# A change to a kernel

A Trainium2 kernel in Tile for eight cores. Each change is traced through the code before it is run; then its result is given, and at the end why.

## The inputs

From the reference program:

~~~python
kernel_name = 'mk_xattn_seq_d2_seqx_r2_ea539b'
~~~

The reference program's inputs, by name, type and shape, before any split over the cores:

~~~text
x: bfloat16 [4, 1024, 512]
ctx_768: bfloat16 [4, 1024, 384]
L0_xattn_Wq: bfloat16 [512, 1024]
L0_xattn_Wk: bfloat16 [384, 1024]
L0_xattn_Wv: bfloat16 [384, 1024]
L0_xattn_Wo: bfloat16 [1024, 512]
L0_xattn_bo: bfloat16 [512]
L0_xattn_gamma: bfloat16 [512]
L0_xattn_beta: bfloat16 [512]
L1_xattn_norm_w: bfloat16 [512]
L1_xattn_wq: bfloat16 [512, 512]
L1_xattn_wkv: bfloat16 [384, 1024]
L1_xattn_wout: bfloat16 [512, 512]
~~~

## The kernel

This version passes the check below.

~~~python
import ml_dtypes
import numpy as np
from collections import deque
from contextlib import ExitStack
from concourse import bass, mybir
from concourse.libnrt import PhysicalAddress, logical_to_physical_core_id
from concourse.kernels.custom_comms.operand import get_peer_info
F32 = mybir.dt.float32
BF = mybir.dt.bfloat16
ALU = mybir.AluOpType
ACTF = mybir.ActivationFunctionType
AX = mybir.AxisListType
ET = mybir.EngineType
P = 128
SHIFT = 30.0
RMIN, RMAX = 1e-36, 1e30
GROUPS = [list(range(8))]
def input_shard_spec():
    return {
        "x": (("core_a", "core_b"), "hbm", None),
        "ctx_768": (("core_a", "core_b"), "hbm", None),
    }
def _rope_tables():
    inv_freq = 1.0 / 10000.0 ** (np.arange(0, 32, 2, dtype=np.float32) / 32)
    t = np.arange(1024, dtype=np.float32)
    fr = np.einsum("i,j->ij", t, inv_freq).astype(np.float32)
    c, s = np.cos(fr), np.sin(fr)
    return np.ascontiguousarray(np.concatenate([c, c, -s, s], axis=-1).astype(ml_dtypes.bfloat16))
def _phys(arm, rank):
    base = arm.logical - arm.logical % 8
    phys = logical_to_physical_core_id(base + rank, arm.node_id_4)
    return PhysicalAddress.from_phys(phys, node_id=arm.node_id_4)
def _peer(arm, sender, rank):
    return get_peer_info(sender, _phys(arm, rank))
def kernel(tc, ins, outs):
    nc = tc.nc
    out = outs[0]
    pid = nc.sync.partition_id()
    half = pid % 2
    x_d = ins["x"].rearrange("a t d -> (a t) d")
    ctx_d = ins["ctx_768"].rearrange("a t d -> (a t) d")
    rope = nc.inline_tensor(_rope_tables(), name="rope_tab")
    ident_d = nc.inline_tensor(np.eye(128).astype(ml_dtypes.bfloat16), name="ident_tab")
    with ExitStack() as es:
        sb = es.enter_context(tc.tile_pool(name="sb", bufs=1))
        wk2 = es.enter_context(tc.tile_pool(name="wk2", bufs=2))
        pP = es.enter_context(tc.tile_pool(name="pP", bufs=6))
        psS = es.enter_context(tc.psum_pool(name="psS", bufs=3))
        psA = es.enter_context(tc.psum_pool(name="psA", bufs=1))
        psM = es.enter_context(tc.psum_pool(name="psM", bufs=1))
        mhalf = sb.tile([P, 16], F32, name="mhalf")
        nc.gpsimd.memset(mhalf[:], -0.5)
        ident = sb.tile([P, P], BF, name="ident")
        gb = sb.tile([P, 8], F32, name="gb")
        gam, bet = gb[:, 0:4], gb[:, 4:8]
        nw = sb.tile([P, 4], F32, name="nw")
        bo = sb.tile([P, 512], BF, name="bo")
        x_sb = sb.tile([P, 4, 512], BF, name="x_sb")
        ctx_sb = sb.tile([P, 4, 384], BF, name="ctx_sb")
        wk_sb = sb.tile([P, 3, 1024], BF, name="wk_sb")
        wq_sb = sb.tile([P, 4, 1024], BF, name="wq_sb", tag="wq")
        wv_sb = sb.tile([P, 3, 1024], BF, name="wv_sb")
        wo_sb = sb.tile([P, 8, 512], BF, name="wo_sb")
        w1q_sb = sb.tile([P, 4, 512], BF, name="w1q_sb")
        w1kv_sb = sb.tile([P, 3, 1024], BF, name="w1kv_sb")
        w1o_sb = sb.tile([P, 4, 512], BF, name="w1o_sb")
        rtab = sb.tile([P, 4, 4, 16], BF, name="rtab")
        x_r = x_d[:, :].rearrange("(n p) d -> p n d", p=P)
        ctx_r = ctx_d[:, :].rearrange("(n p) d -> p n d", p=P)
        wk_r = ins["L0_xattn_Wk"].rearrange("(k p) n -> p k n", p=P)
        wq_r = ins["L0_xattn_Wq"].rearrange("(k p) n -> p k n", p=P)
        wv_r = ins["L0_xattn_Wv"].rearrange("(k p) n -> p k n", p=P)
        small = sb.tile([P, 12], BF, name="small")
        nc.sync.dma_start(x_sb[:, 0:2, :], x_r[:, 0:2, :])
        nc.scalar.dma_start(ident[:], ident_d[:, :])
        nc.scalar.dma_start(ctx_sb[:], ctx_r)
        with nc.allow_non_contiguous_dma(reason="small"):
            nc.sync.dma_start(small[:, 0:4], ins["L0_xattn_gamma"].rearrange("(k p) -> p k", p=P))
            nc.sync.dma_start(small[:, 4:8], ins["L0_xattn_beta"].rearrange("(k p) -> p k", p=P))
        nc.sync.dma_start(wk_sb[:, :, 0:256], wk_r[:, :, 0:256])
        nc.scalar.dma_start(wq_sb[:, :, 0:256], wq_r[:, :, 0:256])
        nc.sync.dma_start(wv_sb[:, :, 0:512], wv_r[:, :, 0:512])
        nc.sync.dma_start(wk_sb[:, :, 256:1024], wk_r[:, :, 256:1024])
        nc.sync.dma_start(wq_sb[:, :, 256:1024], wq_r[:, :, 256:1024])
        nc.sync.dma_start(x_sb[:, 2:4, :], x_r[:, 2:4, :])
        nc.sync.dma_start(wv_sb[:, :, 512:1024], wv_r[:, :, 512:1024])
        with nc.allow_non_contiguous_dma(reason="small"):
            nc.sync.dma_start(small[:, 8:12], ins["L1_xattn_norm_w"].rearrange("(k p) -> p k", p=P))
        nc.sync.dma_start(bo[:], ins["L0_xattn_bo"].rearrange("(o n) -> o n", o=1).broadcast_to([P, 512]))
        nc.sync.dma_start(rtab[:].rearrange("p n a b -> p n (a b)"),
                          rope[bass.ds(half * 512, 512), :].rearrange("(n p) c -> p n c", p=P))
        nc.sync.dma_start(w1kv_sb[:], ins["L1_xattn_wkv"].rearrange("(k p) n -> p k n", p=P))
        nc.sync.dma_start(wo_sb[:], ins["L0_xattn_Wo"].rearrange("(k p) n -> p k n", p=P))
        nc.sync.dma_start(w1q_sb[:], ins["L1_xattn_wq"].rearrange("(k p) n -> p k n", p=P))
        nc.sync.dma_start(w1o_sb[:], ins["L1_xattn_wout"].rearrange("(k p) n -> p k n", p=P))
        KN, VN = 4 * 512, 4 * 8 * 65
        ctxT = sb.tile([P, 3, 512], BF, name="ctxT")
        hT = sb.tile([P, 4, 512], BF, name="hT", tag="hT")
        KVo = [sb.tile([P, KN + VN], BF, name=f"KVo{g}") for g in range(2)]
        KVr = [sb.tile([P, KN + VN], BF, name=f"KVr{g}") for g in range(2)]
        QT = sb.tile([P, 8, 512], BF, name="QT")
        part = sb.tile([P, 8, 260], F32, name="part", tag="part")
        cur = {}
        def alloc_o():
            cur["O"] = sb.tile([P, 4, 1024], BF, name="O", tag="O")
            cur["OT"] = sb.tile([P, 8, 512], BF, name="OT", tag="OT")
        alloc_o()
        x1 = sb.tile([P, 4, 512], F32, name="x1")
        K1N, V1N = 4 * 512, 4 * 16 * 33
        KV1o = sb.tile([P, K1N + V1N], BF, name="KV1o")
        KV1r = sb.tile([P, K1N + V1N], BF, name="KV1r")
        Q1T = sb.tile([P, 4, 4, 128], BF, name="Q1T")
        q1n = sb.tile([P, 4, 512], BF, name="q1n")
        k1n = sb.tile([P, 4, 512], BF, name="k1n", tag="k1n")
        rec = sb.tile([P, 128], F32, name="rec")
        R0 = rec[:, 0:64].rearrange("p (h q) -> p h q", q=4)
        R1 = rec[:, 64:128].rearrange("p (q h) -> p q h", q=4)
        okm = sb.tile([P, 128], BF, name="okm")
        ok = sb.tile([P, 2], F32, name="ok")
        okb = sb.tile([P, 2], BF, name="okb")
        okall = sb.tile([P, 8, 2], BF, name="okall")
        okc = sb.tile([P, 1], BF, name="okc")
        ones = sb.tile([P, 1], BF, name="ones")
        nc.vector.memset(ones[:], 1.0)
        count = sb.tile([1, 1], mybir.dt.int32, name="count")
        def kt_ap(t, g, p4):
            return t[g][:, p4 * 512:(p4 + 1) * 512]
        def v_ap(t, g):
            return t[g][:, KN:KN + VN].rearrange("p (k h d) -> p k h d", k=4, d=65)
        def v1_ap(t):
            return t[:, K1N:K1N + V1N].rearrange("p (k h d) -> p k h d", k=4, d=33)
        for g in range(2):
            nc.vector.memset(v_ap(KVo, g)[:, :, :, 64:65], 1.0)
        nc.vector.memset(v1_ap(KV1o)[:, :, :, 32:33], 1.0)
        def ring(name, shape, dt):
            return psS.tile(shape, dt, name=name, tag="S")
        def mbank(name, shape, dt):
            return psM.tile(shape, dt, name=name, tag="M")
        def ecopy(eng, dst, src):
            if eng == "a":
                nc.scalar.copy(dst, src)
            else:
                nc.vector.tensor_copy(dst, src)
        st = sb.tile([P, 4, 6], F32, name="st")
        mv = sb.tile([P, 4, 2], F32, name="mv")
        rstd = sb.tile([P, 4], F32, name="rstd")
        xh = sb.tile([P, 4, 512], BF, name="xh", tag="xh")
        def layernorm(b):
            for n in (2 * b, 2 * b + 1):
                nc.vector.bn_stats(st[:, n, :], x_sb[:, n, :])
                nc.vector.bn_aggr(mv[:, n, :], st[:, n, :])
            sl = slice(2 * b, 2 * b + 2)
            nc.vector.tensor_scalar(rstd[:, sl], mv[:, sl, 1], 1e-5, None, ALU.add)
            nc.gpsimd.tensor_tensor(rstd[:, sl], rstd[:, sl], mhalf[:, 0:2], ALU.pow)
            for n in (2 * b, 2 * b + 1):
                nc.vector.tensor_scalar(xh[:, n, :], x_sb[:, n, :], mv[:, n, 0:1], rstd[:, n:n + 1],
                                        ALU.subtract, ALU.mult)
        man = tc.manual_schedule(engines={ET.PE, ET.Activation, ET.DVE, ET.Pool})
        man.__enter__()
        warm = sb.tile([P, 512], BF, name="warm", tag="raw0")
        nc.vector.memset(warm[:], 0.0)
        wps = ring("warm", [P, 512], F32)
        for _ in range(9):
            nc.tensor.matmul(wps[:], lhsT=warm[:, 0:P], rhs=warm[:], start=True, stop=True)
        layernorm(0)
        nc.gpsimd.tensor_copy(gb[:], small[:, 0:8])
        def t_ctx():
            pa = ring("tp", [P, 1024], BF)
            pb = ring("tp", [P, 512], BF)
            for k in range(3):
                for n in range(4):
                    t, c = (pa, k * 4 + n) if k < 2 else (pb, n)
                    nc.tensor.transpose(t[:, c * P:(c + 1) * P], ctx_sb[:, n, k * P:(k + 1) * P], ident[:])
            nc.scalar.copy(ctxT[:, 0:2, :].rearrange("p k c -> p (k c)"), pa[:])
            nc.scalar.copy(ctxT[:, 2, :], pb[:])
        def h_evac(b, k, src, e):
            o = hT[:, k, b * 256:(b + 1) * 256]
            if e == "a":
                nc.scalar.activation(o, src, ACTF.Identity, bias=bet[:, k:k + 1], scale=gam[:, k:k + 1])
            else:
                nc.vector.tensor_scalar(o, src, gam[:, k:k + 1], bet[:, k:k + 1], ALU.mult, ALU.add)
        def t_h0():
            ps = [ring("tp", [P, 512], BF) for _ in range(2)]
            for n in range(2):
                for k in range(4):
                    nc.tensor.transpose(ps[k % 2][:, (k // 2) * 256 + n * P:(k // 2) * 256 + (n + 1) * P],
                                        xh[:, n, k * P:(k + 1) * P], ident[:])
            for k in range(4):
                h_evac(0, k, ps[k % 2][:, (k // 2) * 256:(k // 2 + 1) * 256], "va"[k % 2])
        def t_h1():
            ps = mbank("tp", [P, 1024], BF)
            for k in range(4):
                for n in range(2):
                    nc.tensor.transpose(ps[:, (k * 2 + n) * P:(k * 2 + n + 1) * P],
                                        xh[:, 2 + n, k * P:(k + 1) * P], ident[:])
            for k in range(4):
                h_evac(1, k, ps[:, k * 256:(k + 1) * 256], "v")
            yield 0
        def q_proj(b, p0, np_, e, al=mbank):
            ps = al("qp", [P, np_, 256], F32)
            for i in range(np_):
                p = p0 + i
                for k in range(4):
                    nc.tensor.matmul(ps[:, i, :], lhsT=wq_sb[:, k, p * P:(p + 1) * P],
                                     rhs=hT[:, k, b * 256:(b + 1) * 256], start=(k == 0), stop=(k == 3))
                if i < np_ - 1:
                    yield 1
            ecopy(e, QT[:, p0:p0 + np_, b * 256:(b + 1) * 256], ps[:])
            yield 0
        def k_proj(p0, np_, e, al=mbank):
            ps = al("kp", [P, np_, 512], F32)
            for i in range(np_):
                p = p0 + i
                for k in range(3):
                    nc.tensor.matmul(ps[:, i, :], lhsT=wk_sb[:, k, p * P:(p + 1) * P],
                                     rhs=ctxT[:, k, :], start=(k == 0), stop=(k == 2))
                if i < np_ - 1:
                    yield 1
            o = (p0 % 4) * 512
            ecopy(e, KVo[p0 // 4][:, o:o + 512 * np_], ps[:].rearrange("p a c -> p (a c)"))
            yield 0
        def v_proj(kt0, g, e):
            ps = ring("vp", [P, 2, 512], F32)
            for i in range(2):
                kt = kt0 + i
                for k in range(3):
                    nc.tensor.matmul(ps[:, i, :], lhsT=ctxT[:, k, kt * P:(kt + 1) * P],
                                     rhs=wv_sb[:, k, g * 512:(g + 1) * 512], start=(k == 0), stop=(k == 2))
            ecopy(e, v_ap(KVo, g)[:, kt0:kt0 + 2, :, 0:64], ps[:].rearrange("p a (h d) -> p a h d", d=64))
            yield 0
        def ot_tr(b, g, al=mbank):
            ps = al("otp", [P, 4, 256], BF)
            for i in range(4):
                p = 4 * g + i
                for n in range(2):
                    nc.tensor.transpose(ps[:, i, n * P:(n + 1) * P], cur["O"][:, 2 * b + n, p * P:(p + 1) * P], ident[:])
            nc.vector.tensor_copy(cur["OT"][:, 4 * g:4 * g + 4, b * 256:(b + 1) * 256], ps[:])
            yield 0
        rst = sb.tile([P, 4, 6], F32, name="rst")
        rmv = sb.tile([P, 4, 2], F32, name="rmv")
        rr = sb.tile([P, 4], F32, name="rr")
        xn = sb.tile([P, 4, 512], BF, name="xn", tag="xh")
        xnT = sb.tile([P, 4, 512], BF, name="xnT")
        def wo_proj(q):
            ps = mbank("wo", [P, 512], F32)
            for p in range(8):
                nc.tensor.matmul(ps[:], lhsT=cur["OT"][:, p, q * P:(q + 1) * P], rhs=wo_sb[:, p, :],
                                 start=(p == 0), stop=(p == 7))
                if p % 2 and p < 7:
                    yield 1
            nc.vector.scalar_tensor_tensor(x1[:, q, :], ps[:], 0.125, x1[:, q, :], ALU.mult, ALU.add)
            def post():
                nc.vector.bn_stats(rst[:, q, :], x1[:, q, :])
                nc.vector.bn_aggr(rmv[:, q, :], rst[:, q, :])
                yield 1
                nc.vector.scalar_tensor_tensor(rr[:, q:q + 1], rmv[:, q, 0:1], rmv[:, q, 0:1], rmv[:, q, 1:2],
                                               ALU.mult, ALU.add)
                nc.vector.tensor_scalar(rr[:, q:q + 1], rr[:, q:q + 1], 1e-5, None, ALU.add)
                nc.gpsimd.tensor_tensor(rr[:, q:q + 1], rr[:, q:q + 1], mhalf[:, 0:1], ALU.pow)
                yield 2
                nc.vector.tensor_scalar(xn[:, q, :], x1[:, q, :], rr[:, q:q + 1], None, ALU.mult)
            vq.append([0, post(), ("xn", q)])
            yield 0
        def xn_tr(q, al=mbank):
            ps = al("tp", [P, 512], BF)
            for k in range(4):
                nc.tensor.transpose(ps[:, k * P:(k + 1) * P], xn[:, q, k * P:(k + 1) * P], ident[:])
            nc.vector.tensor_copy(xnT[:, :, q * P:(q + 1) * P], ps[:].rearrange("p (k c) -> p k c", k=4))
            yield 0
        done = set()
        vq = deque()
        def rope_norm(raw, tab, write, qscale):
            t1 = wk2.tile([P, 512], BF, name="t1", tag="t1")
            t2 = wk2.tile([P, 512], BF, name="t2", tag="t2")
            ss = wk2.tile([P, 16], F32, name="ss", tag="ss")
            rnb = wk2.tile([P, 16], BF, name="rnb", tag="rnb")
            r4 = raw[:].rearrange("p (h a d) -> p h a d", a=2, d=16)
            o4 = t2[:].rearrange("p (h a d) -> p h a d", a=2, d=16)
            cosb = tab[:, 0:2, :].rearrange("p a d -> p (a d)").unsqueeze(1).broadcast_to([P, 16, 32])
            nsb = tab[:, 2, :].unsqueeze(1).broadcast_to([P, 16, 16])
            psb = tab[:, 3, :].unsqueeze(1).broadcast_to([P, 16, 16])
            nc.vector.tensor_tensor(t1[:].rearrange("p (h d) -> p h d", d=32),
                                    raw[:].rearrange("p (h d) -> p h d", d=32), cosb, ALU.mult)
            nc.vector.tensor_tensor(o4[:, :, 0, :], r4[:, :, 1, :], nsb, ALU.mult)
            nc.vector.tensor_tensor(o4[:, :, 1, :], r4[:, :, 0, :], psb, ALU.mult)
            yield 1
            nc.vector.tensor_tensor(t1[:], t1[:], t2[:], ALU.add)
            nc.vector.tensor_tensor(t2[:], t1[:], t1[:], ALU.mult)
            yield 1
            nc.vector.tensor_reduce(ss[:], t2[:].rearrange("p (h d) -> p h d", d=32), AX.X, ALU.add)
            nc.vector.tensor_scalar(ss[:], ss[:], 1e-24, qscale, ALU.max, ALU.mult)
            nc.gpsimd.tensor_tensor(rnb[:], ss[:], mhalf[:], ALU.pow)
            yield 4
            write(t1, rnb)
        def k1_proj(kt, e):
            ps = ring("k1p", [P, 512], F32)
            for k in range(3):
                nc.tensor.matmul(ps[:], lhsT=ctxT[:, k, kt * P:(kt + 1) * P], rhs=w1kv_sb[:, k, 0:512],
                                 start=(k == 0), stop=(k == 2))
            def wr(t1, rnb):
                nc.vector.tensor_tensor(k1n[:, kt, :].rearrange("p (h d) -> p h d", d=32),
                                        t1[:].rearrange("p (h d) -> p h d", d=32),
                                        rnb[:].unsqueeze(2).broadcast_to([P, 16, 32]), ALU.mult)
            kv = wk2.tile([P, 512], BF, name="raw", tag="raw")
            ecopy(e, kv[:], ps[:])
            vq.append([0, rope_norm(kv, rtab[:, kt], wr, 1.0), ("k1", kt)])
            yield 0
        def v1_proj(kt, e):
            ps = mbank("v1p", [P, 512], F32)
            for k in range(3):
                nc.tensor.matmul(ps[:], lhsT=ctxT[:, k, kt * P:(kt + 1) * P], rhs=w1kv_sb[:, k, 512:1024],
                                 start=(k == 0), stop=(k == 2))
            ecopy(e, v1_ap(KV1o)[:, kt, :, 0:32], ps[:].rearrange("p (h d) -> p h d", d=32))
            yield 0
        def k1_tr(kt):
            ps = mbank("k1t", [P, 4, P], BF)
            for t in range(4):
                nc.tensor.transpose(ps[:, t, :], k1n[:, kt, t * P:(t + 1) * P], ident[:])
            nc.vector.tensor_copy(KV1o[:, 0:K1N].rearrange("p (t c) -> p t c", t=4)[:, :, kt * P:(kt + 1) * P], ps[:])
            yield 0
        def q1_proj(q):
            ps = mbank("q1p", [P, 512], F32)
            for k in range(4):
                nc.tensor.matmul(ps[:], lhsT=xnT[:, k, q * P:(q + 1) * P], rhs=w1q_sb[:, k, :],
                                 start=(k == 0), stop=(k == 3))
                if k == 1:
                    yield 1
            def wr(t1, rnb):
                nc.vector.tensor_tensor(q1n[:, q, :].rearrange("p (h d) -> p h d", d=32),
                                        t1[:].rearrange("p (h d) -> p h d", d=32),
                                        rnb[:].unsqueeze(2).broadcast_to([P, 16, 32]), ALU.mult)
            raw = wk2.tile([P, 512], BF, name="raw", tag="raw")
            nc.vector.tensor_copy(raw[:], ps[:])
            vq.append([0, rope_norm(raw, rtab[:, q], wr, 1.0 / 32.0), ("q1", q)])
            yield 0
        def q1_tr(q, al=mbank):
            ps = al("q1tp", [P, 4, 128], BF)
            for t in range(4):
                nc.tensor.transpose(ps[:, t, :], q1n[:, q, t * P:(t + 1) * P], ident[:])
            nc.vector.tensor_copy(Q1T[:, q], ps[:])
            yield 0
        O1 = sb.tile([P, 4, 512], BF, name="O1", tag="k1n")
        O1T = sb.tile([P, 4, 512], BF, name="O1T")
        yb = sb.tile([P, 4, 512], BF, name="yb")
        evs = {}
        def o1_tr(q, al=mbank):
            ps = al("o1t", [P, 512], BF)
            for k in range(4):
                nc.tensor.transpose(ps[:, k * P:(k + 1) * P], O1[:, q, k * P:(k + 1) * P], ident[:])
            nc.vector.tensor_copy(O1T[:, :, q * P:(q + 1) * P], ps[:].rearrange("p (k c) -> p k c", k=4))
            yield 0
        def w1o_proj(q):
            ps = mbank("w1o", [P, 512], F32)
            for k in range(4):
                nc.tensor.matmul(ps[:], lhsT=O1T[:, k, q * P:(q + 1) * P], rhs=w1o_sb[:, k, :],
                                 start=(k == 0), stop=(k == 3))
                if k == 1:
                    yield 1
            nc.vector.tensor_tensor(yb[:, q, :], ps[:], x1[:, q, :], ALU.add)
            yield 0
        def check(c, i):
            nc.vector.tensor_scalar(okm[:, c], rec[:, c], RMIN, None, ALU.is_ge)
            nc.vector.scalar_tensor_tensor(okm[:, c], rec[:, c], RMAX, okm[:, c], ALU.is_le, ALU.mult)
            nc.vector.tensor_reduce(ok[:, i:i + 1], okm[:, c], AX.X, ALU.min)
        def share_flags():
            nc.vector.tensor_tensor(okb[:], ok[:, 0:1].broadcast_to([P, 2]), ok[:, 1:2].broadcast_to([P, 2]), ALU.min)
            with tc.collective(replica_groups=GROUPS, shared_outs=[okall[:]], sems=1, stream="flags") as cc:
                inc = cc.remote_dma_broadcast_einops(okall[:], okb[:], remote_sem=cc.sems[0], repeat="R p f -> S p R f")
                cc.wait_inc(cc.sems[0], inc, acquire=[okall[:]])
        def count_flags():
            nc.vector.tensor_reduce(okc[:], okall[:].rearrange("p r f -> p (r f)"), AX.X, ALU.min)
            ps = psA.tile([1, 1], F32, name="cnt", tag="acc")
            nc.tensor.matmul(ps[:], lhsT=okc[:], rhs=ones[:], start=True, stop=True)
            nc.vector.tensor_copy(count[:], ps[:])
        last = {}
        def last_part(u, tr):
            for k in (2 * u, 2 * u + 1):
                nc.tensor.transpose(tr[:, (k % 2) * P:(k % 2 + 1) * P], O1[:, 3, k * P:(k + 1) * P], ident[:])
            nc.vector.tensor_copy(O1T[:, 2 * u:2 * u + 2, 384:512], tr[:].rearrange("p (k c) -> p k c", k=2))
        def last_mm(u, c):
            for k in (2 * u, 2 * u + 1):
                nc.tensor.matmul(last["ps"][:, c], lhsT=O1T[:, k, 384:512], rhs=w1o_sb[:, k, c],
                                 start=(u == 0 and k == 0 and c.start == 0), stop=(k == 3), skip_group_check=True)
        halves = slice(0, 256), slice(256, 512)
        def last_head():
            last_part(0, ring("o1t", [P, 256], BF))
            last["ps"] = mbank("w1o", [P, 512], F32)
            last_mm(0, slice(0, 512))
        def last_tail():
            last_part(1, ring("o1t", [P, 256], BF))
            check(slice(112, 128), 1)
            share_flags()
            for c in halves:
                last_mm(1, c)
                nc.vector.tensor_tensor(yb[:, 3, c], last["ps"][:, c], x1[:, 3, c], ALU.add)
            send_out(3, halves)
        o5 = out.rearrange("b (h n p) d -> (b h) n p d", h=2, p=P)
        evs = {}
        def out_buf(q):
            evs[q] = sb.tile([P, 7, 512], BF, name=f"ev{q}", tag=("wq", "part", "OT", "O")[q])
        def send_out(q, parts=(slice(0, 512),), name="out"):
            out_buf(q)
            ev = evs[q]
            with tc.collective(replica_groups=GROUPS, shared_outs=[ev[:, :, c] for c in parts], sems=len(parts),
                               stream=f"{name}{q}") as cc:
                for arm in tc.SwitchCoreId([ET.Pool, ET.SP], n=128):
                    r = arm.logical % 8
                    pr = _peer(arm, arm.pa, 0) if r else None
                    if not r:
                        cc.wait_entry_barrier(synchronizes=[])
                        inc = sum(bin(_peer(arm, _phys(arm, k), 0).peer_dma_mask).count("1") for k in range(1, 8))
                    for c, sem in zip(parts, cc.sems):
                        if r:
                            cc.remote_dma(ev[:, r - 1, c], yb[:, q, c], remote_sem=sem, pid=pr.peer_pid,
                                          routing_id=pr.peer_routing_id, dma_engine_mask=pr.peer_dma_mask)
                        else:
                            nc.sync.dma_start(o5[0, q, :, c], yb[:, q, c])
                            cc.wait_inc(sem, inc, acquire=[ev[:, :, c]])
                            nc.sync.dma_start(o5[1:8, q, :, c].rearrange("r p d -> p r d"), ev[:, :, c])
        def pair_send(pieces, name):
            with tc.collective(replica_groups=GROUPS, shared_outs=[d[:] for d, _ in pieces],
                               sems=len(pieces), stream=name) as cc:
                for arm in tc.SwitchCoreId([ET.Pool], n=128):
                    pr = _peer(arm, arm.pa, (arm.logical % 8) ^ 1)
                    for (d, s), sem in zip(pieces, cc.sems):
                        cc.remote_dma(d[:], s[:], remote_sem=sem, pid=pr.peer_pid, routing_id=pr.peer_routing_id,
                                      dma_engine_mask=pr.peer_dma_mask)
                        cc.wait_inc(sem, bin(pr.peer_dma_mask).count("1"), acquire=[d[:]])
        def send_kv(g):
            pair_send([(KVr[g], KVo[g])], f"kv{g}")
        def send_kv1():
            pair_send([(KV1r, KV1o)], "l1")
        chunks = []
        def unit(kind, b, u, ks):
            chunks.extend((kind, b, u, k) for k in ks)
        for p in range(8):
            unit("A", 0, p, range(2))
        for p in range(8):
            unit("B", 0, p, range(2, 4))
        for c in "C0 C1 C2 C3 C4 C5 D00 C6 C7 D01 D10 D11 D20 D21 D30 D31".split():
            if c[0] == "C":
                unit("C", 1, int(c[1]), range(4))
            else:
                unit("D", int(c[1]), int(c[2]), range(8))
        n = len(chunks)
        ends = {i for i in range(n) if i + 1 == n or chunks[i][:3] != chunks[i + 1][:3]}
        st_S, st_P, acc = {}, {}, {}
        def src0(kt):
            return (KVo, kt) if kt < 4 else (KVr, kt - 4)
        def src1(kt):
            return (KV1o, kt) if kt < 4 else (KV1r, kt - 4)
        def S(i):
            kind, b, u, kk = chunks[i]
            s = psS.tile([P, 2, 512], F32, name="S", tag="S")
            for j in range(2):
                T, kt = src0(2 * kk + j)
                for h in range(2):
                    r = slice(64 * h, 64 * h + 64)
                    nc.tensor.matmul(s[:, h, j * 256:(j + 1) * 256],
                                     lhsT=kt_ap(T, u // 4, u % 4)[r, kt * P:(kt + 1) * P],
                                     rhs=QT[r, u, b * 256:(b + 1) * 256], start=True, stop=True,
                                     skip_group_check=True)
            st_S[i] = s
        def S1(i):
            _, b, u, kk = chunks[i]
            s = [psS.tile([P, 2, 512], F32, name="S", tag="S") for _ in range(2)]
            for j in range(2):
                T, kt = src1(kk + j)
                for tt in range(2):
                    c = (2 * u + tt) * 512 + kt * P
                    o = j * 256 + tt * P
                    for g in range(4):
                        r = slice(32 * g, 32 * g + 32)
                        nc.tensor.matmul(s[g // 2][:, g % 2, o:o + P], lhsT=T[r, c:c + P], rhs=Q1T[r, b, 2 * u + tt, :],
                                         start=True, stop=True, skip_group_check=True)
            st_S[i], st_S[i + 1] = s
        def E(i):
            kind = chunks[i][0]
            pt = pP.tile([P, 2, 512], BF, name="Pt", tag="Pt")
            nc.scalar.activation(pt[:], st_S.pop(i)[:], ACTF.Exp, bias=(0.0 if kind == "D" else -SHIFT))
            st_P[i] = pt
        def A(i):
            kind, b, u, kk = chunks[i]
            pt = st_P.pop(i)
            if kind != "D":
                first, last = kk == (2 if kind == "B" else 0), kk == (1 if kind == "A" else 3)
                if first:
                    acc[0] = psA.tile([P, 512], F32, name="acc", tag="acc")
                a = acc[0]
                for j in range(2):
                    T, kt = src0(2 * kk + j)
                    for h in range(2):
                        for q in range(2):
                            o = (h * 2 + q) * 65
                            nc.tensor.matmul(a[:, o:o + 65],
                                             lhsT=pt[:, h, j * 256 + q * P:j * 256 + (q + 1) * P],
                                             rhs=v_ap(T, u // 4)[:, kt, 2 * (u % 4) + h, :],
                                             start=(first and j == 0 and h == 0 and q == 0),
                                             stop=(last and j == 1), skip_group_check=True)
                if last:
                    if kind == "A":
                        nc.vector.tensor_copy(part[:, u, :], a[:, 0:260])
                        return
                    t = a
                    if kind == "B":
                        t = wk2.tile([P, 260], F32, name="tot", tag="tot")
                        nc.vector.tensor_tensor(t[:], a[:, 0:260], part[:, u, :], ALU.add)
                    tv = t[:, 0:260].rearrange("p (h q d) -> p h q d", h=2, d=65)
                    rc = R0[:, 2 * u:2 * u + 2, 2 * b:2 * b + 2]
                    nc.vector.reciprocal(rc, tv[:, :, :, 64])
                    nc.vector.tensor_tensor(
                        cur["O"][:, 2 * b:2 * b + 2, u * P:(u + 1) * P].rearrange("p q (h d) -> p h q d", h=2),
                        tv[:, :, :, 0:64], rc.unsqueeze(3).broadcast_to([P, 2, 2, 64]), ALU.mult)
            else:
                if kk == 0:
                    acc[0] = psA.tile([P, 512], F32, name="acc", tag="acc")
                a = acc[0]
                for j in range(2):
                    T, kt = src1(kk - kk % 2 + j)
                    for tt in range(2):
                        for h in range(2):
                            i, c = 4 * tt + 2 * (kk % 2) + h, j * 256 + tt * P
                            nc.tensor.matmul(a[:, i * 33:(i + 1) * 33], lhsT=pt[:, h, c:c + P],
                                             rhs=v1_ap(T)[:, kt, 8 * u + i, :],
                                             start=(kk == 0 and j + tt + h == 0), stop=(kk >= 6 and j == 1),
                                             skip_group_check=True)
                if kk == 7:
                    tv = a[:, 0:264].rearrange("p (h d) -> p h d", d=33)
                    rc = R1[:, b, 8 * u:8 * u + 8]
                    nc.vector.reciprocal(rc, tv[:, :, 32])
                    nc.vector.tensor_tensor(
                        O1[:, b, u * 256:(u + 1) * 256].rearrange("p (h d) -> p h d", d=32),
                        tv[:, :, 0:32], rc.unsqueeze(2).broadcast_to([P, 8, 32]), ALU.mult)
        def run(g):
            if g is not None:
                for _ in g:
                    pass
        def x1_init(q):
            nc.gpsimd.tensor_tensor(x1[:, q, :], x_sb[:, q, :], bo[:], ALU.add)
        def w1q_scale(k):
            nc.gpsimd.tensor_scalar(w1q_sb[:, k, :], w1q_sb[:, k, :], nw[:, k:k + 1], 0.0, ALU.mult, ALU.add)
        def nw_cast():
            nc.gpsimd.tensor_copy(nw[:], small[:, 8:12])
        slots = {}
        def at(slot, fn, *a, step=0, q=1):
            slots.setdefault(slot, []).append((fn, a, step, q))
        at(0, v_proj, 2, 0, "a", q=0)
        at(0, k_proj, 2, 1, "v")
        at(0, q_proj, 0, 2, 2, "v", ring, q=0)
        at(1, layernorm, 1)
        at(2, k_proj, 3, 1, "v")
        at(3, v_proj, 0, 1, "a", q=0)
        at(3, nw_cast)
        at(4, k_proj, 4, 1, "v")
        at(4, q_proj, 0, 4, 2, "v", ring, q=0)
        at(4, send_kv, 0)
        at(6, k_proj, 5, 1, "v")
        at(7, v_proj, 2, 1, "a", q=0)
        at(8, k_proj, 6, 1, "v")
        at(8, q_proj, 0, 6, 2, "v", ring, q=0)
        at(10, k_proj, 7, 1, "v")
        at(11, t_h1)
        at(12, k1_proj, 0, "v", q=0)
        at(13, send_kv, 1)
        at(15, v1_proj, 0, "a")
        at(16, k1_proj, 1, "v", q=0)
        at(18, v1_proj, 1, "a")
        at(20, k1_proj, 2, "v", q=0)
        at(22, k1_tr, 0)
        at(23, q_proj, 1, 0, 2, "a", ring, q=0)
        at(25, k1_proj, 3, "v", q=0)
        at(26, v1_proj, 2, "a")
        at(28, k1_tr, 1)
        at(30, ot_tr, 0, 0)
        at(31, v1_proj, 3, "a")
        at(33, ot_tr, 0, 1)
        at(34, wo_proj, 0, step=1)
        at(31, q_proj, 1, 2, 2, "a", ring, q=0)
        at(38, k1_tr, 2)
        at(41, q_proj, 1, 4, 2, "a", ring, q=0)
        at(42, k1_tr, 3)
        at(42, send_kv1)
        at(43, xn_tr, 0)
        at(44, q1_proj, 0, step=1)
        at(49, ot_tr, 1, 0)
        at(53, q_proj, 1, 6, 2, "a", ring, q=0)
        at(53, q1_tr, 0)
        at(57, wo_proj, 1, step=1)
        at(66, xn_tr, 1)
        at(67, q1_proj, 1, step=1)
        at(73, ot_tr, 1, 1)
        at(74, wo_proj, 2, step=1)
        at(77, q1_tr, 1)
        at(81, o1_tr, 0)
        at(82, xn_tr, 2)
        at(83, q1_proj, 2, step=1)
        at(85, wo_proj, 3, step=1)
        at(89, w1o_proj, 0, step=1)
        at(91, send_out, 0)
        at(92, q1_tr, 2)
        at(94, xn_tr, 3)
        at(95, q1_proj, 3, step=1)
        at(98, o1_tr, 1)
        at(100, w1o_proj, 1, step=2)
        at(103, send_out, 1)
        at(106, q1_tr, 3)
        at(113, o1_tr, 2)
        at(115, w1o_proj, 2, step=2)
        at(118, send_out, 2)
        at(119, check, slice(0, 112), 0)
        at(121, last_head)
        for i in range(4):
            at((13, 18, 22, 26)[i], x1_init, i)
            at(29 + 2 * i, w1q_scale, i)
        needs = {k1_tr: "k1", q1_tr: "q1", xn_tr: "xn"}
        queues = deque(), deque()
        def bg(slot):
            for fn, a, step, q in slots.pop(slot, ()):
                queues[q].append([fn, a, step, slot])
            for run_q in queues:
                while run_q and run_q[0][3] <= slot:
                    it = run_q[0]
                    if it[0] in needs and (needs[it[0]], it[1][0]) not in done:
                        break
                    if it[0] is not None:
                        it[1], it[0] = it[0](*it[1]), None
                    while it[1] is not None and next(it[1], 0):
                        if it[2]:
                            it[3] = slot + it[2]
                            break
                    else:
                        run_q.popleft()
            j = slot + 1
            if slot % 2 == 0 and j in ends:
                return
            for job in vq:
                if job[0] <= slot:
                    w = next(job[1], 0)
                    job[0] = slot + w
                    if not w:
                        vq.remove(job)
                        done.add(job[2])
                    break
        def exact_head(lhsT, ks, vs, d, o):
            s = ring("xs", [P, 1024], F32)
            for i, k in enumerate(ks):
                nc.tensor.matmul(s[:, i * 512:(i + 1) * 512], lhsT=lhsT, rhs=k, start=True, stop=True)
            nmx = wk2.tile([P, 1], F32, name="nmx", tag="nmx")
            den = wk2.tile([P, 1], F32, name="den", tag="den")
            nc.vector.tensor_reduce(nmx[:], s[:], AX.X, ALU.max, negate=True)
            pe = pP.tile([P, 1024], BF, name="pe", tag="Pt")
            nc.scalar.activation(pe[:], s[:], ACTF.Exp, bias=nmx[:], accum_out=den[:])
            nc.vector.reciprocal(den[:], den[:])
            tp = ring("xt", [P, 1024], BF)
            for k in range(8):
                nc.tensor.transpose(tp[:, k * P:(k + 1) * P], pe[:, k * P:(k + 1) * P], ident[:])
            pt = pP.tile([P, 1024], BF, name="pet", tag="Pt")
            nc.vector.tensor_copy(pt[:], tp[:])
            a = psA.tile([P, 64], F32, name="xa", tag="acc")
            for k in range(8):
                nc.tensor.matmul(a[:, 0:d], lhsT=pt[:, k * P:(k + 1) * P], rhs=vs[k], start=(k == 0), stop=(k == 7))
            nc.vector.tensor_scalar(o, a[:, 0:d], den[:], None, ALU.mult)
        def exact():
            def flush():
                while vq:
                    job = vq.popleft()
                    for _ in job[1]:
                        pass
            alloc_o()
            for q in range(4):
                nc.vector.tensor_tensor(x1[:, q, :], x_sb[:, q, :], bo[:], ALU.add)
                for h in range(16):
                    u, r = h // 2, slice(64 * (h % 2), 64 * (h % 2) + 64)
                    exact_head(QT[r, u, q * P:(q + 1) * P], [kt_ap(T, u // 4, u % 4)[r, :] for T in (KVo, KVr)],
                               [v_ap(T, u // 4)[:, k, h % 8, 0:64] for T in (KVo, KVr) for k in range(4)], 64,
                               cur["O"][:, q, h * 64:(h + 1) * 64])
            for b in range(2):
                for g in range(2):
                    run(ot_tr(b, g))
            for q in range(4):
                run(wo_proj(q))
                flush()
                run(xn_tr(q))
                run(q1_proj(q))
                flush()
                run(q1_tr(q))
                for h in range(16):
                    t, r = h // 4, slice(32 * (h % 4), 32 * (h % 4) + 32)
                    exact_head(Q1T[r, q, t, :], [T[r, t * 512:(t + 1) * 512] for T in (KV1o, KV1r)],
                               [v1_ap(T)[:, k, h, 0:32] for T in (KV1o, KV1r) for k in range(4)], 32,
                               O1[:, q, h * 32:(h + 1) * 32])
                run(o1_tr(q))
                run(w1o_proj(q))
            for q in range(4):
                send_out(q, name="exact")
        t_ctx()
        t_h0()
        run(k_proj(0, 1, "a"))
        run(q_proj(0, 0, 1, "v", ring))
        S(0)
        E(0)
        S(1)
        E(1)
        run(k_proj(1, 1, "a"))
        run(q_proj(0, 1, 1, "v", ring))
        run(v_proj(0, 0, "v"))
        nper = n // 2
        for m in range(nper):
            j = 2 * m + 2
            if j < n and chunks[j][0] == "D":
                S1(j)
                E(j)
                E(j + 1)
            elif j < n:
                for j in (j, j + 1):
                    S(j)
                    E(j)
            bg(2 * m)
            for j in (2 * m, 2 * m + 1):
                A(j)
            bg(2 * m + 1)
        assert not slots and not any(queues) and not vq
        last_tail()
        count_flags()
        with tc.If(nc.values_load(count[0:1, 0:1], min_val=0, max_val=P) < P):
            exact()
        man.__exit__(None, None, None)
~~~

## The check

Each version is built for the chip and then run in the instruction-level simulator with its race detector on. The run must end, and the outputs must be finite and agree with the reference within bounds. A version can fail by a data race, a semaphore race, a deadlock, NaN or inf, wrong values, a read of memory that it has not written, or a refusal by the build. The simulator fills memory that was never written with NaN and refuses most reads of bytes that still belong to an earlier tile. Tile gives a tile its slot at its first write; tiles of one tag take their slots in the order in which the code first writes them, while other ready work may be reordered; a deadlock over slots is found when the kernel is built.

## Change 1, to the kernel above

~~~diff
--- before.py
+++ after.py
@@ -99,7 +99,7 @@
         KVo = [sb.tile([P, KN + VN], BF, name=f"KVo{g}") for g in range(2)]
         KVr = [sb.tile([P, KN + VN], BF, name=f"KVr{g}") for g in range(2)]
         QT = sb.tile([P, 8, 512], BF, name="QT")
-        part = sb.tile([P, 8, 260], F32, name="part", tag="part")
+        part = [sb.tile([P, 8, 260], F32, name="part0", tag="part"), sb.tile([P, 4, 260], F32, name="part1")]
         cur = {}
         def alloc_o():
             cur["O"] = sb.tile([P, 4, 1024], BF, name="O", tag="O")
@@ -257,9 +257,9 @@
                                                ALU.mult, ALU.add)
                 nc.vector.tensor_scalar(rr[:, q:q + 1], rr[:, q:q + 1], 1e-5, None, ALU.add)
                 nc.gpsimd.tensor_tensor(rr[:, q:q + 1], rr[:, q:q + 1], mhalf[:, 0:1], ALU.pow)
+                nc.gpsimd.tensor_scalar(xn[:, q, :], x1[:, q, :], rr[:, q:q + 1], 0.0, ALU.mult, ALU.add)
                 yield 2
-                nc.vector.tensor_scalar(xn[:, q, :], x1[:, q, :], rr[:, q:q + 1], None, ALU.mult)
-            vq.append([0, post(), ("xn", q)])
+            vq.appendleft([0, post(), ("xn", q)])
             yield 0
         def xn_tr(q, al=mbank):
             ps = al("tp", [P, 512], BF)
@@ -269,7 +269,7 @@
             yield 0
         done = set()
         vq = deque()
-        def rope_norm(raw, tab, write, qscale):
+        def rope_norm(raw, tab, dst, qscale, eng, gap, wait):
             t1 = wk2.tile([P, 512], BF, name="t1", tag="t1")
             t2 = wk2.tile([P, 512], BF, name="t2", tag="t2")
             ss = wk2.tile([P, 16], F32, name="ss", tag="ss")
@@ -279,31 +279,28 @@
             cosb = tab[:, 0:2, :].rearrange("p a d -> p (a d)").unsqueeze(1).broadcast_to([P, 16, 32])
             nsb = tab[:, 2, :].unsqueeze(1).broadcast_to([P, 16, 16])
             psb = tab[:, 3, :].unsqueeze(1).broadcast_to([P, 16, 16])
-            nc.vector.tensor_tensor(t1[:].rearrange("p (h d) -> p h d", d=32),
-                                    raw[:].rearrange("p (h d) -> p h d", d=32), cosb, ALU.mult)
+            eng.tensor_tensor(t1[:].rearrange("p (h d) -> p h d", d=32),
+                              raw[:].rearrange("p (h d) -> p h d", d=32), cosb, ALU.mult)
             nc.vector.tensor_tensor(o4[:, :, 0, :], r4[:, :, 1, :], nsb, ALU.mult)
             nc.vector.tensor_tensor(o4[:, :, 1, :], r4[:, :, 0, :], psb, ALU.mult)
-            yield 1
+            yield gap
             nc.vector.tensor_tensor(t1[:], t1[:], t2[:], ALU.add)
             nc.vector.tensor_tensor(t2[:], t1[:], t1[:], ALU.mult)
             yield 1
             nc.vector.tensor_reduce(ss[:], t2[:].rearrange("p (h d) -> p h d", d=32), AX.X, ALU.add)
             nc.vector.tensor_scalar(ss[:], ss[:], 1e-24, qscale, ALU.max, ALU.mult)
             nc.gpsimd.tensor_tensor(rnb[:], ss[:], mhalf[:], ALU.pow)
-            yield 4
-            write(t1, rnb)
+            nc.gpsimd.tensor_tensor(dst.rearrange("p (h d) -> p h d", d=32), t1[:].rearrange("p (h d) -> p h d", d=32),
+                                    rnb[:].unsqueeze(2).broadcast_to([P, 16, 32]), ALU.mult)
+            yield wait
         def k1_proj(kt, e):
             ps = ring("k1p", [P, 512], F32)
             for k in range(3):
                 nc.tensor.matmul(ps[:], lhsT=ctxT[:, k, kt * P:(kt + 1) * P], rhs=w1kv_sb[:, k, 0:512],
                                  start=(k == 0), stop=(k == 2))
-            def wr(t1, rnb):
-                nc.vector.tensor_tensor(k1n[:, kt, :].rearrange("p (h d) -> p h d", d=32),
-                                        t1[:].rearrange("p (h d) -> p h d", d=32),
-                                        rnb[:].unsqueeze(2).broadcast_to([P, 16, 32]), ALU.mult)
             kv = wk2.tile([P, 512], BF, name="raw", tag="raw")
             ecopy(e, kv[:], ps[:])
-            vq.append([0, rope_norm(kv, rtab[:, kt], wr, 1.0), ("k1", kt)])
+            vq.append([0, rope_norm(kv, rtab[:, kt], k1n[:, kt, :], 1.0, nc.gpsimd, 2, 5), ("k1", kt)])
             yield 0
         def v1_proj(kt, e):
             ps = mbank("v1p", [P, 512], F32)
@@ -325,13 +322,9 @@
                                  start=(k == 0), stop=(k == 3))
                 if k == 1:
                     yield 1
-            def wr(t1, rnb):
-                nc.vector.tensor_tensor(q1n[:, q, :].rearrange("p (h d) -> p h d", d=32),
-                                        t1[:].rearrange("p (h d) -> p h d", d=32),
-                                        rnb[:].unsqueeze(2).broadcast_to([P, 16, 32]), ALU.mult)
             raw = wk2.tile([P, 512], BF, name="raw", tag="raw")
             nc.vector.tensor_copy(raw[:], ps[:])
-            vq.append([0, rope_norm(raw, rtab[:, q], wr, 1.0 / 32.0), ("q1", q)])
+            vq.appendleft([0, rope_norm(raw, rtab[:, q], q1n[:, q, :], 1.0 / 32.0, nc.vector, 1, 4), ("q1", q)])
             yield 0
         def q1_tr(q, al=mbank):
             ps = al("q1tp", [P, 4, 128], BF)
@@ -431,17 +424,10 @@
         def send_kv1():
             pair_send([(KV1r, KV1o)], "l1")
         chunks = []
-        def unit(kind, b, u, ks):
-            chunks.extend((kind, b, u, k) for k in ks)
-        for p in range(8):
-            unit("A", 0, p, range(2))
-        for p in range(8):
-            unit("B", 0, p, range(2, 4))
-        for c in "C0 C1 C2 C3 C4 C5 D00 C6 C7 D01 D10 D11 D20 D21 D30 D31".split():
-            if c[0] == "C":
-                unit("C", 1, int(c[1]), range(4))
-            else:
-                unit("D", int(c[1]), int(c[2]), range(8))
+        keys = {"A": range(2), "B": range(2, 4), "C": range(4), "D": range(8)}
+        for c in ("A00 A01 A02 A03 A10 A04 A11 A05 A12 A06 A13 A07 B00 B01 B02 B03 B04 B05 B06 B07 B10 B11 B12 B13 "
+                  "C14 C15 C16 C17 D00 D01 D10 D11 D20 D21 D30 D31").split():
+            chunks.extend((c[0], int(c[1]), int(c[2]), k) for k in keys[c[0]])
         n = len(chunks)
         ends = {i for i in range(n) if i + 1 == n or chunks[i][:3] != chunks[i + 1][:3]}
         st_S, st_P, acc = {}, {}, {}
@@ -499,12 +485,12 @@
                                              stop=(last and j == 1), skip_group_check=True)
                 if last:
                     if kind == "A":
-                        nc.vector.tensor_copy(part[:, u, :], a[:, 0:260])
+                        nc.vector.tensor_copy(part[b][:, u, :], a[:, 0:260])
                         return
                     t = a
                     if kind == "B":
                         t = wk2.tile([P, 260], F32, name="tot", tag="tot")
-                        nc.vector.tensor_tensor(t[:], a[:, 0:260], part[:, u, :], ALU.add)
+                        nc.vector.tensor_tensor(t[:], a[:, 0:260], part[b][:, u, :], ALU.add)
                     tv = t[:, 0:260].rearrange("p (h q d) -> p h q d", h=2, d=65)
                     rc = R0[:, 2 * u:2 * u + 2, 2 * b:2 * b + 2]
                     nc.vector.reciprocal(rc, tv[:, :, :, 64])
@@ -549,54 +535,54 @@
         at(0, q_proj, 0, 2, 2, "v", ring, q=0)
         at(1, layernorm, 1)
         at(2, k_proj, 3, 1, "v")
-        at(3, v_proj, 0, 1, "a", q=0)
         at(3, nw_cast)
-        at(4, k_proj, 4, 1, "v")
-        at(4, q_proj, 0, 4, 2, "v", ring, q=0)
-        at(4, send_kv, 0)
-        at(6, k_proj, 5, 1, "v")
-        at(7, v_proj, 2, 1, "a", q=0)
-        at(8, k_proj, 6, 1, "v")
-        at(8, q_proj, 0, 6, 2, "v", ring, q=0)
-        at(10, k_proj, 7, 1, "v")
-        at(11, t_h1)
-        at(12, k1_proj, 0, "v", q=0)
-        at(13, send_kv, 1)
-        at(15, v1_proj, 0, "a")
-        at(16, k1_proj, 1, "v", q=0)
-        at(18, v1_proj, 1, "a")
-        at(20, k1_proj, 2, "v", q=0)
-        at(22, k1_tr, 0)
-        at(23, q_proj, 1, 0, 2, "a", ring, q=0)
-        at(25, k1_proj, 3, "v", q=0)
-        at(26, v1_proj, 2, "a")
-        at(28, k1_tr, 1)
-        at(30, ot_tr, 0, 0)
-        at(31, v1_proj, 3, "a")
-        at(33, ot_tr, 0, 1)
-        at(34, wo_proj, 0, step=1)
-        at(31, q_proj, 1, 2, 2, "a", ring, q=0)
+        at(3, send_kv, 0)
+        at(4, t_h1)
+        at(5, q_proj, 1, 0, 2, "a", ring, q=0)
+        at(6, k_proj, 4, 1, "v")
+        at(7, q_proj, 0, 4, 2, "v", ring, q=0)
+        at(8, v_proj, 0, 1, "a", q=0)
+        at(10, v_proj, 2, 1, "a", q=0)
+        at(10, k_proj, 5, 1, "v")
+        at(12, k_proj, 6, 1, "v")
+        at(13, q_proj, 1, 2, 2, "a", ring, q=0)
+        at(14, q_proj, 0, 6, 2, "v", ring, q=0)
+        at(16, k_proj, 7, 1, "v")
+        at(17, send_kv, 1)
+        at(15, k1_proj, 0, "v", q=0)
+        at(18, v1_proj, 0, "a")
+        at(20, k1_proj, 1, "v", q=0)
+        at(23, v1_proj, 1, "a")
+        at(24, k1_proj, 2, "v", q=0)
+        at(26, k1_tr, 0)
+        at(27, v1_proj, 2, "a")
+        at(29, k1_proj, 3, "v", q=0)
+        at(32, v1_proj, 3, "a")
+        at(33, k1_tr, 1)
+        at(34, ot_tr, 0, 0)
+        at(36, q_proj, 1, 4, 2, "a", ring, q=0)
         at(38, k1_tr, 2)
-        at(41, q_proj, 1, 4, 2, "a", ring, q=0)
-        at(42, k1_tr, 3)
-        at(42, send_kv1)
-        at(43, xn_tr, 0)
-        at(44, q1_proj, 0, step=1)
-        at(49, ot_tr, 1, 0)
-        at(53, q_proj, 1, 6, 2, "a", ring, q=0)
-        at(53, q1_tr, 0)
-        at(57, wo_proj, 1, step=1)
-        at(66, xn_tr, 1)
+        at(41, ot_tr, 0, 1)
+        at(42, wo_proj, 0, step=1)
+        at(46, k1_tr, 3)
+        at(46, send_kv1)
+        at(49, q_proj, 1, 6, 2, "a", ring, q=0)
+        at(50, xn_tr, 0)
+        at(51, q1_proj, 0, step=1)
+        at(54, wo_proj, 1, step=1)
+        at(61, q1_tr, 0)
+        at(62, ot_tr, 1, 0)
+        at(64, xn_tr, 1)
+        at(65, ot_tr, 1, 1)
         at(67, q1_proj, 1, step=1)
-        at(73, ot_tr, 1, 1)
-        at(74, wo_proj, 2, step=1)
+        at(71, wo_proj, 2, step=1)
         at(77, q1_tr, 1)
-        at(81, o1_tr, 0)
-        at(82, xn_tr, 2)
-        at(83, q1_proj, 2, step=1)
-        at(85, wo_proj, 3, step=1)
-        at(89, w1o_proj, 0, step=1)
-        at(91, send_out, 0)
+        at(80, xn_tr, 2)
+        at(81, q1_proj, 2, step=1)
+        at(83, o1_tr, 0)
+        at(84, wo_proj, 3, step=1)
+        at(88, w1o_proj, 0, step=1)
+        at(90, send_out, 0)
         at(92, q1_tr, 2)
         at(94, xn_tr, 3)
         at(95, q1_proj, 3, step=1)
@@ -610,8 +596,8 @@
         at(119, check, slice(0, 112), 0)
         at(121, last_head)
         for i in range(4):
-            at((13, 18, 22, 26)[i], x1_init, i)
-            at(29 + 2 * i, w1q_scale, i)
+            at(8 + i, x1_init, i)
+            at(13 + i, w1q_scale, i)
         needs = {k1_tr: "k1", q1_tr: "q1", xn_tr: "xn"}
         queues = deque(), deque()
         def bg(slot):
@@ -633,14 +619,14 @@
             j = slot + 1
             if slot % 2 == 0 and j in ends:
                 return
-            for job in vq:
+            for job in list(vq):
                 if job[0] <= slot:
                     w = next(job[1], 0)
-                    job[0] = slot + w
-                    if not w:
-                        vq.remove(job)
-                        done.add(job[2])
-                    break
+                    if w:
+                        job[0] = slot + w
+                        break
+                    vq.remove(job)
+                    done.add(job[2])
         def exact_head(lhsT, ks, vs, d, o):
             s = ring("xs", [P, 1024], F32)
             for i, k in enumerate(ks):
~~~

### Trace

1. The hunks, in order.
   - `part` becomes a list: `part0` (tag `part`, 8320 B) and a new `part1` (4·260·4 = 4160 B).
   - `post()`: the `xn` multiply moves from DVE to Pool, before `yield 2`; the job goes in by `appendleft`.
   - `rope_norm`: takes `dst, eng, gap, wait`; the first multiply is on `eng`, the last on Pool, before `yield wait`.
   - `k1_proj` and `q1_proj`: lose `wr`; q1 uses `appendleft`.
   - Chunk list: reordered, with A and B units for b=1, u=0..3.
   - `A()`: uses `part[b]`.
   - Slot table: moved up to slot 92; `x1_init` at 8..11, `w1q_scale` at 13..16.
   - `bg`: a finished job no longer ends the pass over `vq`.

2. Space. Large tiles, in bytes: weights 8192+6144+6144+8192+4096+6144+4096 = 43008. KVo and KVr take 33024, KV1o and KV1r 16640. x_sb, ctx_sb, bo, ctxT, hT and QT take 23552. part0, O, OT and x1 take 32896. Q1T, q1n, k1n, xh, xnT, O1T and yb take 28672. pP is 12288, wk2 about 8430, and the rest about 3000. That is about 201500; with `part1`, about 205700. The Trainium skill's SBUF page leaves about 208 KiB usable, so about 7 KB remain. Does `part1` share the slot of `part0`? It has its own name and no tag; the `KVo{g}` tiles are formed the same way and are live together at bufs=1, so names separate them.

3. Chunk indices. A00 0, A01 2, A02 4, A03 6, A10 8, A04 10, A11 12, A05 14, A12 16, A06 18, A13 20, A07 22; B00..B07 24..38, B10..B13 40..46; C14..C17 48, 52, 56, 60; D00 64 to D31 120. Total 24+24+16+64 = 128. `S(j)` for j=2m+2 comes before `bg(2m)`, so a unit starting at i needs its operands from slots up to i-3.

4. Q and K before their first reads.
   - A02 (limit 1): k 2 and q 2,3 at slot 0. A03 (3): k 3 at 2.
   - A10 (5): `q_proj(1,0,2)` at 5, from `t_h1` at 4, from `layernorm(1)` at 1. Exactly on the limit.
   - A04 (7): k 4 at 6, q 4,5 at 7. A05 (11): k 5 at 10.
   - A12 (13): `q_proj(1,2,2)` at 13. A06 (15): k 6 at 12, q 6,7 at 14. A07 (19): k 7 at 16.
   - C14 (45): q at 36. C16 (53): q at 49.
   Step 0 items run to completion in their slot, and nothing blocks queue 0. Every read follows its writer in the code.

5. V. `A(0)` and `A(1)` come after `bg(0)`, which has `v_proj(2,0)`. A04 is first to use g=1: `A(10)` and `A(11)` follow `bg(10)`, with v halves at 8 and 10. That closes. `send_kv(0)` at slot 3 finds k 0..3 (last at slot 2) and v of g=0. `send_kv(1)` at 17 finds k 7 (16) and v (8, 10). The first KVr reads are S(24) and S(32), later in the code.

6. Can Pool, blocked in a `send_kv` wait, stop a peer through DVE? The k1 job now makes DVE wait for Pool's `t1`. Slot 15's Pool multiply stands before `send_kv(1)`; later jobs stand after it. The peer's send needs `KVo[1]`, whose last writer is at slot 16, and everything before that on DVE waits only on earlier Pool work. All eight cores run the same order with each send before its wait, so every wait points backwards. No cycle.

7. `vq` by hand. Up to slot 46 every even slot returns early, since j is in `ends`.
   - k1(0): steps at 15, 17, 19, ready at 24. k1(1): 21, 23. At 25 k1(0) finishes and k1(1) takes step 3. k1(2): 27, 29. At 31 k1(1) finishes and k1(2) takes step 3. k1(3): 33, 35, 37. k1(2) is done at 37, k1(3) at 43.
   - `k1_tr` at 26, 33, 38, 46: each is after its `done` mark. `send_kv1` at 46 follows all four and `v1_proj(3)` at 32.
   - `raw`, `t1`, `t2`, `ss`, `rnb` have two slots each. Does a third `raw` meet an unread one? Each is read in its job's first step before the next projection (15/20, 21/24, 27/29, 33). At most two are live, with the last use earlier in the code.

8. Later jobs. `wo_proj(0)` runs 42..45; post steps 45, 47, done 49; `xn_tr(0)` 50; `q1_proj(0)` 51, 52; rope 52, 53, 55, ready 59. At 57 post(1) enters in front and takes slot 59, so q1(0) finishes at 60. `q1_tr(0)` at 61. D00 needs slots up to 61: exactly met. q1(1): 68, 69, 71, done 76; `q1_tr(1)` 77, D10's limit is 77: met. q1(2): 82, 83, 84, done 89; `q1_tr` 92, limit 93. q1(3): 96, 97, 98, done 103; `q1_tr` 106, limit 109. `vq` ends empty, so the `not vq` of the assertion holds.

9. O and outputs. `ot_tr(0,0)` at 34 is after A(31), `ot_tr(0,1)` at 41 after A(39), `ot_tr(1,0)` at 62 after A(47), `ot_tr(1,1)` at 65 after A(63). `wo_proj(2)` at 71 follows. `w1o_proj(0)` at 88 follows `wo_proj(3)`, done at 87, and `o1_tr(0)` at 83. R0 is filled by B for b=0 and b=1 u 0..3, and by C for u 4..7, so `check` reads written bytes in R0.

10. Shared tags. `part0` is last read at A(39); `ev1` comes at slot 103. `wq` is last read at 49; `ev0` at 90. `xh` is last read at slot 4, before `xn` at about 47. `k1n` is last read at 46, before `O1` at A(71). For PSUM, the `M` bank's users are all in queue 1, first in first out, so a yielding `wo_proj` keeps others out. Ring tiles are drained by their own copies or `E`. One `acc` is open at a time.

11. Operands. The new Pool instructions touch only SBUF tiles (`x1`, `xn`, `rr`, `raw`, `rtab`, `t1`, `rnb`, `k1n`, `q1n`), never PSUM. `tensor_scalar` has the form of `w1q_scale`. Pool into Pool (`rr` to `xn`, `rnb` to `dst`) stays within the same partitions, hence the same Q7 core, and Tile orders it. Values are the same product. `exact()` drains jobs through `flush`, with the new generators working unchanged. `x1_init` at 8 and `w1q_scale` at 13 only wait longer for their DMAs, and `nw_cast` is at 3.

12. Weighing. No fault was found. The riskiest access is `S1(64)` reading `Q1T[:, 0]`, closed by `at(61, q1_tr, 0)` with q1(0) done at slot 60. Next is the Pool-to-DVE coupling around the sends, closed by step 6. The forecast is a pass.

Verdict before the run: it passes the check (chance of passing: 87 in 100).

### Result

The version passed the check.

## Why change 1 passed

A near version read memory that it had not written, or went out of bounds:

~~~text
concourse.bass_interp.WorkerFailure: Worker process crashed during simulation: 1 (exit code 1), 2 (exit code 1), 3 (exit code 1), 4 (exit code 1), 5 (exit code 1), 6 (exit code 1), 7 (exit code 1), 8 (exit code 1)
Worker 1 raised RuntimeError: Attempt to read data for sbuf tensor Q1T_164 (id: 36) accessed memory that's uninitialized
(The other workers' errors are in this exception's `raised`, and on stderr.)
~~~

From that version to this one (the hunks that bear on the fault; 3 others are left out):

~~~diff
--- before.py
+++ after.py
@@ -258,7 +258,7 @@
                 nc.vector.tensor_scalar(rr[:, q:q + 1], rr[:, q:q + 1], 1e-5, None, ALU.add)
                 nc.gpsimd.tensor_tensor(rr[:, q:q + 1], rr[:, q:q + 1], mhalf[:, 0:1], ALU.pow)
+                nc.gpsimd.tensor_scalar(xn[:, q, :], x1[:, q, :], rr[:, q:q + 1], 0.0, ALU.mult, ALU.add)
                 yield 2
-                nc.vector.tensor_scalar(xn[:, q, :], x1[:, q, :], rr[:, q:q + 1], None, ALU.mult)
-            vq.append([0, post(), ("xn", q)])
+            vq.appendleft([0, post(), ("xn", q)])
             yield 0
         def xn_tr(q, al=mbank):
@@ -298,11 +299,7 @@
                 nc.tensor.matmul(ps[:], lhsT=ctxT[:, k, kt * P:(kt + 1) * P], rhs=w1kv_sb[:, k, 0:512],
                                  start=(k == 0), stop=(k == 2))
-            def wr(t1, rnb):
-                nc.vector.tensor_tensor(k1n[:, kt, :].rearrange("p (h d) -> p h d", d=32),
-                                        t1[:].rearrange("p (h d) -> p h d", d=32),
-                                        rnb[:].unsqueeze(2).broadcast_to([P, 16, 32]), ALU.mult)
             kv = wk2.tile([P, 512], BF, name="raw", tag="raw")
             ecopy(e, kv[:], ps[:])
-            vq.append([0, rope_norm(kv, rtab[:, kt], wr, 1.0, 8), ("k1", kt)])
+            vq.append([0, rope_norm(kv, rtab[:, kt], k1n[:, kt, :], 1.0, nc.gpsimd, 2, 5), ("k1", kt)])
             yield 0
         def v1_proj(kt, e):
@@ -326,11 +323,7 @@
                 if k == 1:
                     yield 1
-            def wr(t1, rnb):
-                nc.vector.tensor_tensor(q1n[:, q, :].rearrange("p (h d) -> p h d", d=32),
-                                        t1[:].rearrange("p (h d) -> p h d", d=32),
-                                        rnb[:].unsqueeze(2).broadcast_to([P, 16, 32]), ALU.mult)
             raw = wk2.tile([P, 512], BF, name="raw", tag="raw")
             nc.vector.tensor_copy(raw[:], ps[:])
-            vq.append([0, rope_norm(raw, rtab[:, q], wr, 1.0 / 32.0, 4), ("q1", q)])
+            vq.appendleft([0, rope_norm(raw, rtab[:, q], q1n[:, q, :], 1.0 / 32.0, nc.vector, 1, 4), ("q1", q)])
             yield 0
         def q1_tr(q, al=mbank):
@@ -557,24 +550,24 @@
         at(16, k_proj, 7, 1, "v")
         at(17, send_kv, 1)
+        at(15, k1_proj, 0, "v", q=0)
         at(18, v1_proj, 0, "a")
-        at(20, k1_proj, 0, "v", q=0)
-        at(22, v1_proj, 1, "a")
-        at(24, k1_proj, 1, "v", q=0)
-        at(26, v1_proj, 2, "a")
-        at(28, k1_proj, 2, "v", q=0)
-        at(32, k1_proj, 3, "v", q=0)
-        at(33, k1_tr, 0)
+        at(20, k1_proj, 1, "v", q=0)
+        at(23, v1_proj, 1, "a")
+        at(24, k1_proj, 2, "v", q=0)
+        at(26, k1_tr, 0)
+        at(27, v1_proj, 2, "a")
+        at(29, k1_proj, 3, "v", q=0)
+        at(32, v1_proj, 3, "a")
+        at(33, k1_tr, 1)
         at(34, ot_tr, 0, 0)
-        at(37, v1_proj, 3, "a")
-        at(37, k1_tr, 1)
-        at(38, q_proj, 1, 4, 2, "a", ring, q=0)
+        at(36, q_proj, 1, 4, 2, "a", ring, q=0)
+        at(38, k1_tr, 2)
         at(41, ot_tr, 0, 1)
         at(42, wo_proj, 0, step=1)
-        at(47, k1_tr, 2)
-        at(48, k1_tr, 3)
-        at(48, send_kv1)
+        at(46, k1_tr, 3)
+        at(46, send_kv1)
         at(49, q_proj, 1, 6, 2, "a", ring, q=0)
-        at(51, xn_tr, 0)
-        at(52, q1_proj, 0, step=1)
+        at(50, xn_tr, 0)
+        at(51, q1_proj, 0, step=1)
         at(54, wo_proj, 1, step=1)
         at(61, q1_tr, 0)
@@ -627,12 +620,12 @@
             if slot % 2 == 0 and j in ends:
                 return
-            for job in vq:
+            for job in list(vq):
                 if job[0] <= slot:
                     w = next(job[1], 0)
-                    job[0] = slot + w
-                    if not w:
-                        vq.remove(job)
-                        done.add(job[2])
-                    break
+                    if w:
+                        job[0] = slot + w
+                        break
+                    vq.remove(job)
+                    done.add(job[2])
         def exact_head(lhsT, ks, vs, d, o):
             s = ring("xs", [P, 1024], F32)
~~~

The rule comes from the code and the message. A job gated by `needs` runs only once its `vq` job is in `done`. If it is late, `S1` is traced before `q1_tr` has written `Q1T`, and the simulator reports uninitialized memory.

The tightest places are units D00 and D10, where `q1_tr` runs on the last slot that serves; D00 comes first. `S1(64)` is traced before `bg(62)`, so `at(61, q1_tr, 0)` must run on its own slot. By recount, post(0) finishes at 49, `xn_tr(0)` runs at 50, and `q1_proj(0)` at 51 and 52. The rope steps fall at 52, 53 and 55, and q1(0) finishes at 60. The earlier `k1_proj` slots, the wait of 5, and the `bg` loop that lets a finished job pass without using up the slot have k1(3) done at 43, before `k1_tr(3)` at 46, so queue 1 is not held up. `appendleft` does not help at D00: `vq` is empty when post(0) and q1(0) enter it, and post(1), put in front at 57, costs q1(0) slot 59.

In the near version, k1 jobs start at 20 to 32, wait 8, and each finish costs a slot's pass. By recount, k1(3) finishes at 55, so `k1_tr(3)` at the head of queue 1 holds `q1_proj(0)` until 56 and 57. Its rope steps fall at 57, 59 and 60, and it is ready at 64, after `S1(64)`. The message names `Q1T_164` but no reader; `S1(64)` is likely. Which single hunk would have been enough was not run.

On a chip. No chip run of this version is shown, and a pass in the simulator leaves that open.

The trace in hindsight. The forecast was right. Step 8 decided it: its slots (60 for q1(0), 76, 89 and 103 for the others) recount correctly, as do step 7's k1 slots.

Step 6 is false in "blocked in a `send_kv` wait" as far as it means `cc.wait_inc`: by default `cc.wait_inc` executes nothing and holds no engine; later reads and writes of the acquired `KVr` buffers wait. Its conclusion of no cycle stands.

Step 10 is false in "are all in queue 1": `run(k_proj(0, 1, "a"))` and `run(k_proj(1, 1, "a"))` take the `M` tag before the loop, outside the queues, and `exact()` takes it after the loop. Nor is every ring tile drained by a copy or `E`: nothing reads the warm-up tile `wps`.

The result settles the space doubt of step 2 and the slot order.

To carry over. When a hand-slotted schedule gates jobs on a `done` set, recount the slot at which each job finishes, including passes lost to `ends` and to other jobs, against the last slot before the code that reads its result is traced.
